# A change to a kernel

A Trainium2 kernel in raw Bass. Each change is traced through the code before it is run; then its result is given, and at the end why.

## The inputs

From the reference program:

~~~python
kernel_name = 'mk_rec_standalone_d1_rec_r8_7b5d07'
_drawn_inputs = setup_inputs
def setup_inputs(seed: int=0):
    np.random.seed(seed)
    _w = jnp.asarray
    def _rec_inputs():
        import jax
        import jax.numpy as jnp
        _rk = jax.random.key(seed)
        r_padded_embeddings = -0.000161372 + 0.999968 * jax.random.normal(jax.random.fold_in(_rk, 1), (512, 200, 128), jnp.float32)
        r_lengths = jax.random.randint(jax.random.fold_in(_rk, 2), (512,), 1, 200, jnp.int32)
        return (r_padded_embeddings, r_lengths)
    r_padded_embeddings, r_lengths = _rec_inputs()
    def _L0_rec_setup():
        import jax, jax.numpy as jnp
        import numpy as np
        LN_EPS = 1e-05
        key = jax.random.key(seed)
        k1, k2, k3 = jax.random.split(key, 3)
        B, L, D = (512, 200, 128)
        padded_embeddings = jax.random.normal(k1, (B, L, D), dtype=jnp.float32)
        lengths = jnp.maximum(jax.random.randint(k2, (B,), 0, L), 1).astype(jnp.int64)
        w_att = jax.random.normal(k3, (D,), dtype=jnp.float32) * (1.0 / np.sqrt(D))
        b_att = jnp.zeros((1,), dtype=jnp.float32)
        ln_gamma = jnp.ones((D,), dtype=jnp.float32)
        ln_beta = jnp.zeros((D,), dtype=jnp.float32)
        return {'padded_embeddings': padded_embeddings, 'lengths': lengths, 'w_att': w_att, 'b_att': b_att, 'ln_gamma': ln_gamma, 'ln_beta': ln_beta}
    _L0_rec_all = _L0_rec_setup()
    _L0_rec_in = {k: v for k, v in _L0_rec_all.items() if k in ('w_att', 'b_att', 'ln_gamma', 'ln_beta')}
    del _L0_rec_all
    return {'r_padded_embeddings': r_padded_embeddings, 'r_lengths': r_lengths, 'L0_rec_w_att': _L0_rec_in['w_att'], 'L0_rec_b_att': _L0_rec_in['b_att'], 'L0_rec_ln_gamma': _L0_rec_in['ln_gamma'], 'L0_rec_ln_beta': _L0_rec_in['ln_beta']}
def setup_inputs(seed=0):
    import zlib
    import numpy as np
    out = dict(_drawn_inputs(seed))
    spreads = {'L0_rec_ln_gamma': (1.0, 0.2), 'L0_rec_ln_beta': (0.0, 0.1)}
    factors = {}
    for name, (base, spread) in spreads.items():
        noise = np.random.default_rng([zlib.crc32(name.encode()), seed]).standard_normal(out[name].shape)
        drawn = base * np.exp(spread * noise) if base else spread * noise
        out[name] = jnp.asarray(drawn.astype(out[name].dtype))
    for name, factor in factors.items():
        out[name] = (out[name] * factor).astype(out[name].dtype)
    return out
~~~

## The kernel

This version passes the check below.

~~~python
from contextlib import ExitStack
import concourse.bass as bass
from concourse import mybir
ALU = mybir.AluOpType
ACT = mybir.ActivationFunctionType
AX_X = mybir.AxisListType.X
F32 = mybir.dt.float32
I32 = mybir.dt.int32
P = 128
LN_EPS = 1e-5
MASKED = -3.0e38
def attention_pool_layernorm(nc, x, lengths, w_att, b_att, ln_gamma, ln_beta, out):
    B, L, D = x.shape
    SEGS = 8
    ROWS = L // SEGS
    TB = P // SEGS
    TILES = B // TB
    PB = 2 * TB
    GROUPS = P // PB
    SLOTS = 2 * GROUPS
    ROUNDS = TILES // SLOTS
    BUFS = 4
    QUAD = 32
    LAST, LAST_ROUND = TILES - 1, ROUNDS - 1
    LAST_PAIR = TILES // 2 - 1
    FIRST_LOADS = ((0, 8), (8, 17), (17, ROWS))
    LOADS = ((0, ROWS),)
    LAST_LOADS = ((0, 8), (8, 17), (17, 22), (22, ROWS))
    POOL_PARTS = ((3, 8), (8, 12))
    POOL_FIRST, POOL_ROWS = 3, 9
    DVE_SPREAD = 9
    HEAD = 6
    def tile(g, i):
        return SLOTS * g + i
    def pair_of(g, i):
        return GROUPS * g + i // 2
    def since(g, i, n):
        return not isinstance(g, int) or tile(g, i) >= n
    def is_first(g, i):
        return isinstance(g, int) and tile(g, i) == 0
    def is_last(g, i):
        return isinstance(g, int) and tile(g, i) == LAST
    def loads_of(g, i):
        return FIRST_LOADS if is_first(g, i) else LAST_LOADS if is_last(g, i) else LOADS
    def load_with(g, i, j):
        return [k for k, (lo, hi) in enumerate(loads_of(g, i)) if lo <= j < hi][0]
    DVE_ROWS = [j for j in range(ROWS) if not POOL_PARTS[0][0] <= j < POOL_PARTS[-1][1]]
    def each_tile(eng, step):
        for t in range(HEAD):
            step(0, t)
        with eng.Fori(0, LAST_ROUND) as g:
            for i in range(HEAD, HEAD + SLOTS):
                step(g, i)
        for i in range(HEAD, SLOTS):
            step(LAST_ROUND, i)
    assert L % SEGS == 0 and D == P and PB == 32 and TILES % SLOTS == 0 and SLOTS % BUFS == 0
    x_tiles = x.rearrange("(t b) (s j) d -> t (b s) (j d)", b=TB, s=SEGS)
    out_rounds = out.rearrange("(g p) d -> p g d", p=P)
    len_tiles = lengths.rearrange("(t b) -> t b", b=TB)
    with ExitStack() as ctx:
        def sb(name, shape, dt=F32):
            return ctx.enter_context(nc.sbuf_tensor(name, shape, dt))
        def psum(name, shape):
            return ctx.enter_context(nc.psum_tensor(name, shape, F32))
        def sem(name):
            return ctx.enter_context(nc.semaphore(name))
        xs = [sb(f"x_slot{s}", [P, ROWS, D]) for s in range(SLOTS)]
        ones = sb("ones", [1, P])
        rows_in = sb("rows_in", [1, 3 * D + 1])
        w_rep = sb("w_rep", [P, D])
        rest_rep = sb("rest_rep", [P, 2 * D + 1])
        gamma_rep, beta_rep, b_rep = rest_rep[:, 0:D], rest_rep[:, D:2 * D], rest_rep[:, 2 * D:2 * D + 1]
        ident = sb("ident", [P, P])
        sel = sb("sel", [P, 3 * TB])
        fold = sb("fold", [P, PB])
        len_i = sb("len_i", [TILES, TB], I32)
        len_f = sb("len_f", [TILES, TB])
        len_off = sb("len_off", [TILES, TB])
        len_end = sb("len_end", [TILES, TB])
        len_exp = sb("len_exp", [TILES, TB, SEGS])
        pos = sb("pos", [P, ROWS])
        is_pad = sb("is_pad", [P, TILES, ROWS])
        dve_prods = sb("dve_prods", [P, 2, ROWS - POOL_ROWS, D])
        pool_prods = sb("pool_prods", [P, 2, POOL_ROWS, D])
        scores = sb("scores", [P, BUFS, ROWS])
        masked = sb("masked", [P, BUFS, ROWS])
        seg_max = sb("seg_max", [P, 2, QUAD])
        turned = sb("turned", [P, 2, QUAD])
        neg_batch_max = sb("neg_batch_max", [P, 2, QUAD // SEGS])
        neg_max = sb("neg_max", [P, 2, QUAD])
        probs = sb("probs", [P, BUFS, ROWS])
        seg_sum = sb("seg_sum", [P, BUFS])
        weights = sb("weights", [P, BUFS, ROWS, PB])
        partial = sb("partial", [P, 2, D])
        raw = sb("raw", [P, ROUNDS, D])
        stats = sb("stats", [P, 6])
        mean_var = sb("mean_var", [P, 2])
        var = sb("var", [P, ROUNDS])
        eps_z2 = sb("eps_z2", [P, ROUNDS])
        std = sb("std", [P, ROUNDS])
        rstd = sb("rstd", [P, ROUNDS])
        scaled = sb("scaled", [P, ROUNDS, D])
        result = sb("result", [P, ROUNDS, D])
        vec_ps = psum("vec_ps", [P, 512])
        w_ps, gamma_ps = vec_ps[:, 0:D], vec_ps[:, D:2 * D]
        penalty = psum("penalty", [P, 2 * 512])[:, :].rearrange("p (t j) -> p t j", t=TILES)[:, :, 0:ROWS]
        partial_ps = [psum(f"partial_ps{k}", [P, 512]) for k in range(2)]
        raw_ps = psum("raw_ps", [P, 512])
        z_ps = psum("z_ps", [P, 512])
        len_ps = raw_ps[:, 0:TILES]
        w_landed = sem("w_landed")
        len_landed = sem("len_landed")
        rest_landed = sem("rest_landed")
        ones_made = sem("ones_made")
        select_step = sem("select_step")
        consts_made = sem("consts_made")
        zeros_written = sem("zeros_written")
        setup_step = sem("setup_step")
        len_exp_ready = sem("len_exp_ready")
        len_p_ready = sem("len_p_ready")
        w_ps_ready = sem("w_ps_ready")
        w_rep_ready = sem("w_rep_ready")
        rest_ps_ready = sem("rest_ps_ready")
        rest_rep_ready = sem("rest_rep_ready")
        x_landed = [sem(f"x_landed{s}") for s in range(SLOTS)]
        x_first_landed = [sem(f"x_first_landed{k}") for k in range(1, len(FIRST_LOADS))]
        x_end_landed = [sem(f"x_end_landed{k}") for k in range(1, len(LAST_LOADS))]
        dve_scores = sem("dve_scores")
        prods_ready = sem("prods_ready")
        act_scores = sem("act_scores")
        masked_ready = sem("masked_ready")
        seg_max_ready = sem("seg_max_ready")
        turned_ready = sem("turned_ready")
        batch_max_ready = sem("batch_max_ready")
        neg_max_ready = sem("neg_max_ready")
        probs_ready = sem("probs_ready")
        weights_ready = sem("weights_ready")
        end_weights_ready = sem("end_weights_ready")
        tiles_summed = sem("tiles_summed")
        partial_copied = sem("partial_copied")
        raw_summed = sem("raw_summed")
        z_summed = sem("z_summed")
        raw_copied = sem("raw_copied")
        stats_ready = sem("stats_ready")
        mean_var_ready = sem("mean_var_ready")
        eps_z2_ready = sem("eps_z2_ready")
        std_ready = sem("std_ready")
        rstd_ready = sem("rstd_ready")
        var_ready = sem("var_ready")
        scaled_ready = sem("scaled_ready")
        result_ready = sem("result_ready")
        out_written = sem("out_written")
        def row_vector(v):
            return v.rearrange("(o d) -> o d", o=1)
        def wait_landed(eng, g, i, k):
            if k == 0:
                eng.wait_ge(x_landed[i % SLOTS], 16 * (g + i // SLOTS + 1))
            else:
                eng.wait_ge((x_first_landed if is_first(g, i) else x_end_landed)[k - 1], 16)
        def of_round(buf, g):
            return buf[:, bass.ds(g, 1), :].rearrange("p o d -> p (o d)")
        block = ctx.enter_context(nc.Block())
        @block.sync
        def _(sp):
            def load(g, i):
                s = i % SLOTS
                for k, (lo, hi) in enumerate(loads_of(g, i)):
                    landed = x_landed[s] if k == 0 else (x_first_landed if is_first(g, i) else x_end_landed)[k - 1]
                    sp.dma_start(xs[s][:, lo:hi, :].rearrange("p j d -> p (j d)"),
                                 x_tiles[tile(g, i), :, lo * D:hi * D]).then_inc(landed, 16)
            for i in range(SLOTS):
                load(0, i)
            with sp.Fori(1, LAST_ROUND) as g:
                for i in range(SLOTS):
                    sp.wait_ge(tiles_summed, tile(g, i) - SLOTS + 1)
                    load(g, i)
            for i in range(SLOTS):
                sp.wait_ge(tiles_summed, tile(LAST_ROUND, i) - SLOTS + 1)
                load(LAST_ROUND, i)
            sp.wait_ge(result_ready, LAST_ROUND)
            sp.dma_start(out_rounds[:, 0:LAST_ROUND, :], result[:, 0:LAST_ROUND, :]).then_inc(out_written, 16)
            sp.wait_ge(result_ready, ROUNDS)
            sp.dma_start(out_rounds[:, LAST_ROUND, :], result[:, LAST_ROUND, :]).then_inc(out_written, 16)
            sp.wait_ge(out_written, 2 * 16)
        @block.gpsimd
        def _(pool):
            pool.memset(ident[:, :], 1.0).then_inc(select_step, 1)
            pool.memset(sel[:, :], 1.0).then_inc(select_step, 1)
            pool.wait_ge(select_step, 2)
            pool.affine_select(out=ident[:, :], in_=ident[:, :], compare_op=ALU.is_equal, fill=0.0, base=0,
                               pattern=[[-1, P]], channel_multiplier=1).then_inc(consts_made, 1)
            pool.affine_select(out=sel[:, :], in_=sel[:, :], compare_op=ALU.is_ge, fill=0.0, base=SEGS * TB,
                               pattern=[[-SEGS, 3 * TB]], channel_multiplier=1).then_inc(select_step, 1)
            pool.wait_ge(select_step, 3)
            pool.affine_select(out=sel[:, :], in_=sel[:, :], compare_op=ALU.is_ge, fill=0.0,
                               base=SEGS - 1 - SEGS * TB,
                               pattern=[[SEGS, 3 * TB]], channel_multiplier=-1).then_inc(consts_made, 1)
            pool.iota(pos[:, :], pattern=[[1, ROWS]], base=0, channel_multiplier=ROWS,
                      allow_small_or_imprecise_dtypes=True).then_inc(consts_made, 1)
            pool.iota(len_off[:, :], pattern=[[L, TB]], base=0, channel_multiplier=0,
                      allow_small_or_imprecise_dtypes=True).then_inc(consts_made, 1)
            pool.memset(seg_max[:, :, :], 0.0).then_inc(zeros_written, 1)
            for b in range(BUFS):
                other = (1 - b % 2) * TB
                pool.memset(weights[:, b, :, other:other + TB], 0.0).then_inc(zeros_written, 1)
            pool.wait_ge(consts_made, 4)
            pool.wait_ge(zeros_written, 1 + BUFS)
            pool.wait_ge(w_rep_ready, 1)
            def multiply(g, i):
                if since(g, i, 2):
                    pool.wait_ge(act_scores, tile(g, i) - 1)
                waited = -1
                for lo, hi in POOL_PARTS:
                    k = load_with(g, i, hi - 1)
                    if k > waited:
                        wait_landed(pool, g, i, k)
                        waited = k
                    pool.tensor_tensor(pool_prods[:, i % 2, lo - POOL_FIRST:hi - POOL_FIRST, :],
                                       xs[i % SLOTS][:, lo:hi, :],
                                       w_rep[:, :].unsqueeze(1).to_broadcast([P, hi - lo, D]),
                                       ALU.mult).then_inc(prods_ready, 1)
            def spread(g, i, lo=0, hi=ROWS):
                b, half = i % BUFS, i % 2
                pool.wait_ge(probs_ready, tile(g, i) + 1)
                if since(g, i, BUFS):
                    pool.wait_ge(tiles_summed, tile(g, i) - BUFS + 1)
                pool.tensor_tensor(
                    weights[:, b, lo:hi, half * TB:(half + 1) * TB],
                    probs[:, b, lo:hi].unsqueeze(2).to_broadcast([P, hi - lo, TB]),
                    sel[:, TB:2 * TB].unsqueeze(1).to_broadcast([P, hi - lo, TB]),
                    ALU.mult).then_inc(weights_ready, 1)
            def step(g, i):
                multiply(g, i)
                if since(g, i, 2):
                    spread(g, i - 2)
            each_tile(pool, step)
            spread(LAST_ROUND, SLOTS - 2)
            spread(LAST_ROUND, SLOTS - 1, lo=0, hi=DVE_SPREAD)
        @block.scalar
        def _(act):
            act.dma_start(rows_in[:, 0:D], row_vector(w_att)).then_inc(w_landed, 16)
            act.dma_start(len_i[:, :], len_tiles).then_inc(len_landed, 16)
            act.dma_start(rows_in[:, D:2 * D], row_vector(ln_gamma)).then_inc(rest_landed, 16)
            act.dma_start(rows_in[:, 2 * D:3 * D], row_vector(ln_beta)).then_inc(rest_landed, 16)
            act.dma_start(rows_in[:, 3 * D:3 * D + 1], row_vector(b_att)).then_inc(rest_landed, 16)
            act.wait_ge(w_ps_ready, 1)
            act.copy(w_rep[:, :], z_ps[:, 0:D]).then_inc(w_rep_ready, 1)
            act.wait_ge(rest_ps_ready, 1)
            act.copy(rest_rep[:, :], z_ps[:, D:3 * D + 1]).then_inc(rest_rep_ready, 1)
            def sum_row(g, i, j):
                prods = pool_prods[:, i % 2, j - POOL_FIRST, :]
                done = act.activation(prods, prods, ACT.Copy, accum_out=scores[:, i % BUFS, j:j + 1])
                if j == POOL_PARTS[-1][1] - 1:
                    done.then_inc(act_scores, 1)
            def exponentials(g, i, chain):
                b = i % BUFS
                if since(g, i, BUFS):
                    act.wait_ge(z_summed, pair_of(g, i) - 1)
                act.wait_ge(neg_max_ready, chain + 1)
                act.activation(probs[:, b, :], masked[:, b, :], ACT.Exp, bias=neg_max[:, i // 2 % 2, i % 2:i % 2 + 1],
                               accum_out=seg_sum[:, b:b + 1]).then_inc(probs_ready, 1)
            def copy_partial(g, i):
                half = i // 2 % 2
                act.wait_ge(tiles_summed, tile(g, i) + 2)
                act.copy(partial[:, half, :], partial_ps[half][:, 0:D]).then_inc(partial_copied, 1)
            def square_z(g):
                act.wait_ge(z_summed, GROUPS * (g + 1))
                act.activation(eps_z2[:, bass.ds(g, 1)], z_ps[:, 0:1], ACT.Square,
                               scale=LN_EPS ** 0.5).then_inc(eps_z2_ready, 1)
            def step(g, i):
                if since(g, i, BUFS):
                    act.wait_ge(masked_ready, pair_of(g, i) - 1)
                for n, (lo, hi) in enumerate(POOL_PARTS):
                    act.wait_ge(prods_ready, 2 * tile(g, i) + n + 1)
                    for j in range(lo, hi):
                        sum_row(g, i, j)
                    if n == 0 and is_last(g, i):
                        exponentials(g, i - 1, LAST_PAIR)
                    elif n == 0 and since(g, i, 2) and i % 2 == 0:
                        exponentials(g, i - 2, pair_of(g, i) - 1)
                        exponentials(g, i - 1, pair_of(g, i) - 1)
                if since(g, i, 4) and i % 2 == 0:
                    copy_partial(g, i - 4)
                if since(g, i, SLOTS) and i % SLOTS == 3:
                    square_z(g + i // SLOTS - 1)
            each_tile(act, step)
            copy_partial(LAST_ROUND, SLOTS - 4)
            exponentials(LAST_ROUND, SLOTS - 1, LAST_PAIR + 1)
            def deviation(g):
                act.wait_ge(eps_z2_ready, g + 1)
                if g == LAST_ROUND:
                    act.wait_ge(mean_var_ready, ROUNDS)
                    variance = mean_var[:, 1:2]
                else:
                    act.wait_ge(var_ready, g + 1)
                    variance = var[:, g:g + 1]
                act.activation(std[:, g:g + 1], variance, ACT.Sqrt,
                               bias=eps_z2[:, g:g + 1]).then_inc(std_ready, 1)
            for g in range(LAST_ROUND):
                deviation(g)
            square_z(LAST_ROUND)
            copy_partial(LAST_ROUND, SLOTS - 2)
            deviation(LAST_ROUND)
        @block.tensor
        def _(pe):
            pe.wait_ge(ones_made, 1)
            pe.wait_ge(w_landed, 16)
            pe.matmul(z_ps[:, 0:D], ones[:, :], rows_in[:, 0:D], start=True, stop=True)
            pe.matmul(w_ps, ones[:, :], rows_in[:, 0:D], start=True, stop=True).then_inc(w_ps_ready, 1)
            pe.wait_ge(rest_landed, 3 * 16)
            pe.wait_ge(w_rep_ready, 1)
            pe.matmul(z_ps[:, D:3 * D + 1], ones[:, :], rows_in[:, D:3 * D + 1],
                      start=True, stop=True).then_inc(rest_ps_ready, 1)
            pe.wait_ge(consts_made, 4)
            pe.wait_ge(len_exp_ready, 1)
            pe.matmul(len_ps, len_exp[:, :, :].rearrange("t b s -> t (b s)"),
                      ident[0:TILES, 0:TILES], start=True, stop=True).then_inc(len_p_ready, 1)
            def weighted_sums(g, i):
                half, b = i % 2, i % BUFS
                into = partial_ps[i // 2 % 2]
                if half == 0 and since(g, i, BUFS):
                    pe.wait_ge(partial_copied, pair_of(g, i) - 1)
                pe.wait_ge(weights_ready, tile(g, i) + 1)
                for j in range(ROWS):
                    if is_last(g, i) and j == DVE_SPREAD:
                        pe.wait_ge(end_weights_ready, 1)
                    m = half * ROWS + j
                    q = m % GROUPS
                    done = pe.matmul(into[PB * q:PB * (q + 1), 0:D], weights[:, b, j, :],
                                     xs[i % SLOTS][:, j, :],
                                     start=(m < GROUPS), stop=(m >= 2 * ROWS - GROUPS))
                done.then_inc(tiles_summed, 1)
            def sum_z(g, i):
                q, b = i // 2 % GROUPS, i % BUFS
                rows = slice(PB * q, PB * (q + 1))
                if q == 0 and since(g, i, SLOTS):
                    pe.wait_ge(eps_z2_ready, g + i // SLOTS)
                pe.wait_ge(probs_ready, tile(g, i) + 2)
                pe.matmul(z_ps[rows, 0:1], sel[:, TB:3 * TB], seg_sum[:, b:b + 1], start=True, stop=False)
                pe.matmul(z_ps[rows, 0:1], sel[:, 0:2 * TB], seg_sum[:, b + 1:b + 2],
                          start=False, stop=True).then_inc(z_summed, 1)
            def fold_groups(g, i):
                q = i // 2 % GROUPS
                if q == 0 and since(g, i, SLOTS):
                    pe.wait_ge(raw_copied, g + i // SLOTS)
                pe.wait_ge(partial_copied, pair_of(g, i) + 1)
                pe.matmul(raw_ps[PB * q:PB * (q + 1), 0:D], fold[:, :], partial[:, i // 2 % 2, :],
                          start=True, stop=True).then_inc(raw_summed, 1)
            def step(g, i):
                if is_last(g, i):
                    sum_z(g, i - 1)
                weighted_sums(g, i)
                if i % 2 == 1 and not is_last(g, i):
                    sum_z(g, i - 1)
                if i % 2 == 0 and since(g, i, 2):
                    fold_groups(g, i - 2)
            each_tile(pe, step)
            fold_groups(LAST_ROUND, SLOTS - 2)
        @block.vector
        def _(dve):
            def expand_lengths():
                dve.wait_ge(len_landed, 16)
                dve.tensor_copy(len_f[:, :], len_i[:, :]).then_inc(setup_step, 1)
                dve.wait_ge(setup_step, 2)
                dve.tensor_tensor(len_end[:, :], len_f[:, :], len_off[:, :], ALU.add).then_inc(setup_step, 1)
                dve.wait_ge(setup_step, 3)
                dve.tensor_copy(len_exp[:, :, :],
                                len_end[:, :].unsqueeze(2).to_broadcast([TILES, TB, SEGS])).then_inc(len_exp_ready, 1)
            def make_penalty():
                dve.wait_ge(len_p_ready, 1)
                dve.tensor_tensor(is_pad[:, :, :], pos[:, :].unsqueeze(1).to_broadcast([P, TILES, ROWS]),
                                  len_ps.unsqueeze(2).to_broadcast([P, TILES, ROWS]),
                                  ALU.is_ge).then_inc(setup_step, 1)
                dve.wait_ge(setup_step, 4)
                dve.wait_ge(rest_rep_ready, 1)
                dve.tensor_copy(gamma_ps, gamma_rep).then_inc(setup_step, 1)
                dve.tensor_scalar(penalty, is_pad[:, :, :], MASKED, b_rep,
                                  ALU.mult, ALU.add).then_inc(setup_step, 1)
                dve.wait_ge(setup_step, 6)
            def score_rows(g, i, lo, hi):
                waited = max([load_with(g, i, j) for j in DVE_ROWS[:lo]], default=-1)
                for n, j in list(enumerate(DVE_ROWS))[lo:hi]:
                    k = load_with(g, i, j)
                    if k > waited:
                        wait_landed(dve, g, i, k)
                        waited = k
                    done = dve.tensor_tensor_reduce(dve_prods[:, i % 2, n, :], xs[i % SLOTS][:, j, :],
                                                    w_ps, 1.0, 0.0, ALU.mult, ALU.add,
                                                    scores[:, i % BUFS, j:j + 1])
                    if j == DVE_ROWS[-1]:
                        done.then_inc(dve_scores, 1)
            def mask(c, g, i, n):
                b = i % BUFS
                dve.wait_ge(dve_scores, tile(g, i) + n)
                dve.wait_ge(act_scores, tile(g, i) + n)
                dve.tensor_tensor(masked[:, b:b + n, :], scores[:, b:b + n, :], penalty[:, bass.ds(tile(g, i), n), :],
                                  ALU.add).then_inc(masked_ready, 1)
            def segment_max(c, g, i, n):
                b, h, v = i % BUFS, i % 2, i // 2 % 2
                dve.wait_ge(masked_ready, c + 1)
                dve.tensor_reduce(seg_max[:, v, h:h + n], masked[:, b:b + n, :], AX_X,
                                  ALU.max).then_inc(seg_max_ready, 1)
            def turn(c, g, i, n):
                v = i // 2 % 2
                dve.wait_ge(seg_max_ready, c + 1)
                dve.transpose(turned[:, v, :], seg_max[:, v, :]).then_inc(turned_ready, 1)
            def across_segments(c, g, i, n):
                v = i // 2 % 2
                dve.wait_ge(turned_ready, c + 1)
                dve.tensor_reduce(neg_batch_max[:, v, :], turned[:, v, :].rearrange("p (b s) -> p b s", s=SEGS),
                                  AX_X, ALU.max, negate=True).then_inc(batch_max_ready, 1)
            def turn_back(c, g, i, n):
                v = i // 2 % 2
                dve.wait_ge(batch_max_ready, c + 1)
                dve.transpose(neg_max[:, v, :].rearrange("p (b s) -> p b s", s=SEGS),
                              neg_batch_max[:, v, :].unsqueeze(2).to_broadcast([P, QUAD // SEGS, SEGS])
                              ).then_inc(neg_max_ready, 1)
            CHAIN = (mask, segment_max, turn, across_segments, turn_back)
            def read_raw(g):
                dve.wait_ge(raw_summed, GROUPS * (g + 1))
                dve.bn_stats(stats[:, :], raw_ps[:, 0:D]).then_inc(stats_ready, 1)
            def moments(g):
                dve.bn_aggr(mean_var[:, :], stats[:, :]).then_inc(mean_var_ready, 1)
            def centre(g, r, gamma):
                dve.wait_ge(mean_var_ready, g + 1)
                dve.scalar_tensor_tensor(of_round(scaled, g), r, mean_var[:, 0:1], gamma,
                                         ALU.subtract, ALU.mult).then_inc(scaled_ready, 1)
            def reciprocals(lo, hi):
                dve.wait_ge(std_ready, hi)
                dve.reciprocal(rstd[:, lo:hi], std[:, lo:hi]).then_inc(rstd_ready, 1)
            def normalise(g):
                dve.wait_ge(rstd_ready, 1 if g < LAST_ROUND else 2)
                dve.wait_ge(scaled_ready, g + 1)
                dve.scalar_tensor_tensor(result[:, g, :], scaled[:, g, :], rstd[:, g:g + 1], beta_rep,
                                         ALU.mult, ALU.add).then_inc(result_ready, 1)
            dve.memset(ones[:, :], 1.0).then_inc(ones_made, 1)
            dve.wait_ge(consts_made, 4)
            dve.tensor_reduce(fold[:, :], ident[:, :].rearrange("p (q c) -> p c q", q=GROUPS), AX_X,
                              ALU.add).then_inc(setup_step, 1)
            dve.wait_ge(w_ps_ready, 1)
            CHAIN_AT = 5
            def step(g, i):
                links = ()
                if is_last(g, i):
                    links, c, first, n = CHAIN, LAST_PAIR, i - 1, 1
                elif i % 2 == 0 and since(g, i, 2):
                    links, c, first, n = CHAIN, pair_of(g, i) - 1, i - 2, 2
                score_rows(g, i, 0, CHAIN_AT)
                for m, link in enumerate(links):
                    link(c, g, first, n)
                    score_rows(g, i, CHAIN_AT + m, CHAIN_AT + m + 1)
                done, s = g + i // SLOTS - 1, i % SLOTS
                score_rows(g, i, CHAIN_AT + len(links), len(DVE_ROWS) - 1)
                if since(g, i, SLOTS) and s == 5:
                    dve.wait_ge(stats_ready, done + 1)
                score_rows(g, i, len(DVE_ROWS) - 1, len(DVE_ROWS))
                if since(g, i, SLOTS) and s == 4:
                    read_raw(done)
                    dve.tensor_copy(of_round(raw, done), raw_ps[:, 0:D]).then_inc(raw_copied, 1)
                if since(g, i, SLOTS) and s == 5:
                    moments(done)
                    dve.wait_ge(mean_var_ready, done + 1)
                    dve.tensor_copy(var[:, bass.ds(done, 1)], mean_var[:, 1:2]).then_inc(var_ready, 1)
                    dve.wait_ge(raw_copied, done + 1)
                    centre(done, of_round(raw, done), gamma_ps)
                if isinstance(g, int) and tile(g, i) == 0:
                    expand_lengths()
                if isinstance(g, int) and tile(g, i) == 1:
                    make_penalty()
                    dve.wait_ge(zeros_written, 1)
            each_tile(dve, step)
            for link in CHAIN:
                link(LAST_PAIR + 1, LAST_ROUND, SLOTS - 1, 1)
            dve.wait_ge(probs_ready, TILES)
            dve.wait_ge(tiles_summed, LAST - BUFS + 1)
            b, half = LAST % BUFS, LAST % 2
            dve.tensor_tensor(
                weights[:, b, DVE_SPREAD:ROWS, half * TB:(half + 1) * TB],
                probs[:, b, DVE_SPREAD:ROWS].unsqueeze(2).to_broadcast([P, ROWS - DVE_SPREAD, TB]),
                sel[:, TB:2 * TB].unsqueeze(1).to_broadcast([P, ROWS - DVE_SPREAD, TB]),
                ALU.mult).then_inc(end_weights_ready, 1)
            reciprocals(0, LAST_ROUND)
            for g in range(LAST_ROUND):
                normalise(g)
            g = LAST_ROUND
            read_raw(g)
            dve.wait_ge(stats_ready, ROUNDS)
            moments(g)
            dve.wait_ge(scaled_ready, LAST_ROUND)
            centre(g, raw_ps[:, 0:D], gamma_rep)
            reciprocals(g, ROUNDS)
            normalise(g)
_INS = ['r_padded_embeddings', 'r_lengths', 'L0_rec_w_att', 'L0_rec_b_att', 'L0_rec_ln_gamma', 'L0_rec_ln_beta']
def kernel(**inputs):
    import numpy as _np
    import concourse.bacc as _bacc
    from concourse import mybir as _mybir
    from concourse.bass_utils import run_bass_kernel_spmd as _run
    nc = _bacc.Bacc("TRN2", target_bir_lowering=False, num_devices=1)
    arrays, args = {}, []
    for name in _INS:
        a = _np.ascontiguousarray(inputs[name])
        arrays[f"in_{name}_dram"] = a
        args.append(nc.dram_tensor(f"in_{name}_dram", a.shape, _mybir.dt.from_np(a.dtype), kind="ExternalInput").ap())
    B, _, D = inputs['r_padded_embeddings'].shape
    args.append(nc.dram_tensor("out_dram", (B, D), _mybir.dt.float32, kind="ExternalOutput").ap())
    attention_pool_layernorm(nc, *args)
    r = _run(nc, [arrays], core_ids=[0])
    return r.results[0]["out_dram"]
~~~

## The check

Each version is built for the chip and then run in the instruction-level simulator with its race detector on. The run must end, and the outputs must be finite and agree with the reference within bounds. A version can fail by a data race, a semaphore race, a deadlock, NaN or inf, wrong values, a read of memory that it has not written, or a refusal by the build. The simulator fills memory that was never written with NaN and refuses most reads of bytes that still belong to an earlier tile.

## Change 1, to the kernel above

~~~diff
--- before.py
+++ after.py
@@ -25,10 +25,12 @@
     LAST_PAIR = TILES // 2 - 1
     FIRST_LOADS = ((0, 8), (8, 17), (17, ROWS))
     LOADS = ((0, ROWS),)
-    LAST_LOADS = ((0, 8), (8, 17), (17, 22), (22, ROWS))
+    LATE_LOADS = ((0, 12), (12, ROWS))
+    LAST_LOADS = ((0, 9), (9, 17), (17, 22), (22, ROWS))
     POOL_PARTS = ((3, 8), (8, 12))
+    LAST_POOL_PARTS = ((3, 9),)
     POOL_FIRST, POOL_ROWS = 3, 9
-    DVE_SPREAD = 9
+    END_SPREADS = ((0, 5), (5, 14), (14, ROWS))
     HEAD = 6
     def tile(g, i):
         return SLOTS * g + i
@@ -40,11 +42,18 @@
         return isinstance(g, int) and tile(g, i) == 0
     def is_last(g, i):
         return isinstance(g, int) and tile(g, i) == LAST
+    def is_late(g, i):
+        return isinstance(g, int) and tile(g, i) == LAST - 1
     def loads_of(g, i):
-        return FIRST_LOADS if is_first(g, i) else LAST_LOADS if is_last(g, i) else LOADS
+        return (FIRST_LOADS if is_first(g, i) else LAST_LOADS if is_last(g, i) else
+                LATE_LOADS if is_late(g, i) else LOADS)
+    def pool_parts_of(g, i):
+        return LAST_POOL_PARTS if is_last(g, i) else POOL_PARTS
+    def dve_rows_of(g, i):
+        parts = pool_parts_of(g, i)
+        return [j for j in range(ROWS) if not parts[0][0] <= j < parts[-1][1]]
     def load_with(g, i, j):
         return [k for k, (lo, hi) in enumerate(loads_of(g, i)) if lo <= j < hi][0]
-    DVE_ROWS = [j for j in range(ROWS) if not POOL_PARTS[0][0] <= j < POOL_PARTS[-1][1]]
     def each_tile(eng, step):
         for t in range(HEAD):
             step(0, t)
@@ -80,7 +89,7 @@
         len_exp = sb("len_exp", [TILES, TB, SEGS])
         pos = sb("pos", [P, ROWS])
         is_pad = sb("is_pad", [P, TILES, ROWS])
-        dve_prods = sb("dve_prods", [P, 2, ROWS - POOL_ROWS, D])
+        dve_prods = sb("dve_prods", [P, 2, len(dve_rows_of(LAST_ROUND, SLOTS - 1)), D])
         pool_prods = sb("pool_prods", [P, 2, POOL_ROWS, D])
         scores = sb("scores", [P, BUFS, ROWS])
         masked = sb("masked", [P, BUFS, ROWS])
@@ -124,7 +133,11 @@
         rest_rep_ready = sem("rest_rep_ready")
         x_landed = [sem(f"x_landed{s}") for s in range(SLOTS)]
         x_first_landed = [sem(f"x_first_landed{k}") for k in range(1, len(FIRST_LOADS))]
+        x_late_landed = [sem(f"x_late_landed{k}") for k in range(1, len(LATE_LOADS))]
         x_end_landed = [sem(f"x_end_landed{k}") for k in range(1, len(LAST_LOADS))]
+        is_pad_ready = sem("is_pad_ready")
+        penalty_ready = sem("penalty_ready")
+        gamma_ps_ready = sem("gamma_ps_ready")
         dve_scores = sem("dve_scores")
         prods_ready = sem("prods_ready")
         act_scores = sem("act_scores")
@@ -152,11 +165,12 @@
         out_written = sem("out_written")
         def row_vector(v):
             return v.rearrange("(o d) -> o d", o=1)
+        def landed_of(g, i, k):
+            if k == 0:
+                return x_landed[i % SLOTS]
+            return (x_first_landed if is_first(g, i) else x_late_landed if is_late(g, i) else x_end_landed)[k - 1]
         def wait_landed(eng, g, i, k):
-            if k == 0:
-                eng.wait_ge(x_landed[i % SLOTS], 16 * (g + i // SLOTS + 1))
-            else:
-                eng.wait_ge((x_first_landed if is_first(g, i) else x_end_landed)[k - 1], 16)
+            eng.wait_ge(landed_of(g, i, k), 16 * (g + i // SLOTS + 1) if k == 0 else 16)
         def of_round(buf, g):
             return buf[:, bass.ds(g, 1), :].rearrange("p o d -> p (o d)")
         block = ctx.enter_context(nc.Block())
@@ -165,9 +179,8 @@
             def load(g, i):
                 s = i % SLOTS
                 for k, (lo, hi) in enumerate(loads_of(g, i)):
-                    landed = x_landed[s] if k == 0 else (x_first_landed if is_first(g, i) else x_end_landed)[k - 1]
                     sp.dma_start(xs[s][:, lo:hi, :].rearrange("p j d -> p (j d)"),
-                                 x_tiles[tile(g, i), :, lo * D:hi * D]).then_inc(landed, 16)
+                                 x_tiles[tile(g, i), :, lo * D:hi * D]).then_inc(landed_of(g, i, k), 16)
             for i in range(SLOTS):
                 load(0, i)
             with sp.Fori(1, LAST_ROUND) as g:
@@ -210,7 +223,7 @@
                 if since(g, i, 2):
                     pool.wait_ge(act_scores, tile(g, i) - 1)
                 waited = -1
-                for lo, hi in POOL_PARTS:
+                for lo, hi in pool_parts_of(g, i):
                     k = load_with(g, i, hi - 1)
                     if k > waited:
                         wait_landed(pool, g, i, k)
@@ -219,23 +232,24 @@
                                        xs[i % SLOTS][:, lo:hi, :],
                                        w_rep[:, :].unsqueeze(1).to_broadcast([P, hi - lo, D]),
                                        ALU.mult).then_inc(prods_ready, 1)
-            def spread(g, i, lo=0, hi=ROWS):
+            def spread(g, i):
                 b, half = i % BUFS, i % 2
                 pool.wait_ge(probs_ready, tile(g, i) + 1)
                 if since(g, i, BUFS):
                     pool.wait_ge(tiles_summed, tile(g, i) - BUFS + 1)
                 pool.tensor_tensor(
-                    weights[:, b, lo:hi, half * TB:(half + 1) * TB],
-                    probs[:, b, lo:hi].unsqueeze(2).to_broadcast([P, hi - lo, TB]),
-                    sel[:, TB:2 * TB].unsqueeze(1).to_broadcast([P, hi - lo, TB]),
+                    weights[:, b, :, half * TB:(half + 1) * TB],
+                    probs[:, b, :].unsqueeze(2).to_broadcast([P, ROWS, TB]),
+                    sel[:, TB:2 * TB].unsqueeze(1).to_broadcast([P, ROWS, TB]),
                     ALU.mult).then_inc(weights_ready, 1)
             def step(g, i):
                 multiply(g, i)
-                if since(g, i, 2):
+                if since(g, i, 3) and not is_last(g, i):
+                    spread(g, i - 3)
+                if is_late(g, i) or is_last(g, i):
                     spread(g, i - 2)
             each_tile(pool, step)
             spread(LAST_ROUND, SLOTS - 2)
-            spread(LAST_ROUND, SLOTS - 1, lo=0, hi=DVE_SPREAD)
         @block.scalar
         def _(act):
             act.dma_start(rows_in[:, 0:D], row_vector(w_att)).then_inc(w_landed, 16)
@@ -245,12 +259,10 @@
             act.dma_start(rows_in[:, 3 * D:3 * D + 1], row_vector(b_att)).then_inc(rest_landed, 16)
             act.wait_ge(w_ps_ready, 1)
             act.copy(w_rep[:, :], z_ps[:, 0:D]).then_inc(w_rep_ready, 1)
-            act.wait_ge(rest_ps_ready, 1)
-            act.copy(rest_rep[:, :], z_ps[:, D:3 * D + 1]).then_inc(rest_rep_ready, 1)
             def sum_row(g, i, j):
                 prods = pool_prods[:, i % 2, j - POOL_FIRST, :]
                 done = act.activation(prods, prods, ACT.Copy, accum_out=scores[:, i % BUFS, j:j + 1])
-                if j == POOL_PARTS[-1][1] - 1:
+                if j == pool_parts_of(g, i)[-1][1] - 1:
                     done.then_inc(act_scores, 1)
             def exponentials(g, i, chain):
                 b = i % BUFS
@@ -259,6 +271,12 @@
                 act.wait_ge(neg_max_ready, chain + 1)
                 act.activation(probs[:, b, :], masked[:, b, :], ACT.Exp, bias=neg_max[:, i // 2 % 2, i % 2:i % 2 + 1],
                                accum_out=seg_sum[:, b:b + 1]).then_inc(probs_ready, 1)
+            def add_penalty():
+                act.wait_ge(is_pad_ready, 1)
+                act.activation(penalty, is_pad[:, :, :], ACT.Identity, bias=b_rep, scale=MASKED).then_inc(penalty_ready, 1)
+            def copy_raw(g):
+                act.wait_ge(stats_ready, g + 1)
+                act.copy(of_round(raw, g), raw_ps[:, 0:D]).then_inc(raw_copied, 1)
             def copy_partial(g, i):
                 half = i // 2 % 2
                 act.wait_ge(tiles_summed, tile(g, i) + 2)
@@ -270,20 +288,28 @@
             def step(g, i):
                 if since(g, i, BUFS):
                     act.wait_ge(masked_ready, pair_of(g, i) - 1)
-                for n, (lo, hi) in enumerate(POOL_PARTS):
+                for n, (lo, hi) in enumerate(pool_parts_of(g, i)):
                     act.wait_ge(prods_ready, 2 * tile(g, i) + n + 1)
                     for j in range(lo, hi):
                         sum_row(g, i, j)
+                    if n == 0 and is_first(g, i):
+                        act.wait_ge(rest_ps_ready, 1)
+                        act.copy(rest_rep[:, :], z_ps[:, D:3 * D + 1]).then_inc(rest_rep_ready, 1)
                     if n == 0 and is_last(g, i):
                         exponentials(g, i - 1, LAST_PAIR)
                     elif n == 0 and since(g, i, 2) and i % 2 == 0:
                         exponentials(g, i - 2, pair_of(g, i) - 1)
                         exponentials(g, i - 1, pair_of(g, i) - 1)
-                if since(g, i, 4) and i % 2 == 0:
-                    copy_partial(g, i - 4)
+                    elif n == 0 and since(g, i, 5) and i % 2 == 1:
+                        copy_partial(g, i - 5)
+                if is_first(g, i):
+                    add_penalty()
                 if since(g, i, SLOTS) and i % SLOTS == 3:
                     square_z(g + i // SLOTS - 1)
+                if since(g, i, SLOTS) and i % SLOTS == 4:
+                    copy_raw(g + i // SLOTS - 1)
             each_tile(act, step)
+            copy_partial(LAST_ROUND, SLOTS - 6)
             copy_partial(LAST_ROUND, SLOTS - 4)
             exponentials(LAST_ROUND, SLOTS - 1, LAST_PAIR + 1)
             def deviation(g):
@@ -320,10 +346,13 @@
                 into = partial_ps[i // 2 % 2]
                 if half == 0 and since(g, i, BUFS):
                     pe.wait_ge(partial_copied, pair_of(g, i) - 1)
-                pe.wait_ge(weights_ready, tile(g, i) + 1)
+                if not is_last(g, i):
+                    pe.wait_ge(weights_ready, tile(g, i) + 1)
                 for j in range(ROWS):
-                    if is_last(g, i) and j == DVE_SPREAD:
-                        pe.wait_ge(end_weights_ready, 1)
+                    if is_last(g, i):
+                        for n, (lo, hi) in enumerate(END_SPREADS):
+                            if j == lo:
+                                pe.wait_ge(end_weights_ready, n + 1)
                     m = half * ROWS + j
                     q = m % GROUPS
                     done = pe.matmul(into[PB * q:PB * (q + 1), 0:D], weights[:, b, j, :],
@@ -366,20 +395,17 @@
                 dve.wait_ge(setup_step, 3)
                 dve.tensor_copy(len_exp[:, :, :],
                                 len_end[:, :].unsqueeze(2).to_broadcast([TILES, TB, SEGS])).then_inc(len_exp_ready, 1)
-            def make_penalty():
+            def find_padding():
                 dve.wait_ge(len_p_ready, 1)
                 dve.tensor_tensor(is_pad[:, :, :], pos[:, :].unsqueeze(1).to_broadcast([P, TILES, ROWS]),
                                   len_ps.unsqueeze(2).to_broadcast([P, TILES, ROWS]),
-                                  ALU.is_ge).then_inc(setup_step, 1)
-                dve.wait_ge(setup_step, 4)
+                                  ALU.is_ge).then_inc(is_pad_ready, 1)
                 dve.wait_ge(rest_rep_ready, 1)
-                dve.tensor_copy(gamma_ps, gamma_rep).then_inc(setup_step, 1)
-                dve.tensor_scalar(penalty, is_pad[:, :, :], MASKED, b_rep,
-                                  ALU.mult, ALU.add).then_inc(setup_step, 1)
-                dve.wait_ge(setup_step, 6)
+                dve.tensor_copy(gamma_ps, gamma_rep).then_inc(gamma_ps_ready, 1)
             def score_rows(g, i, lo, hi):
-                waited = max([load_with(g, i, j) for j in DVE_ROWS[:lo]], default=-1)
-                for n, j in list(enumerate(DVE_ROWS))[lo:hi]:
+                rows = dve_rows_of(g, i)
+                waited = max([load_with(g, i, j) for j in rows[:lo]], default=-1)
+                for n, j in list(enumerate(rows))[lo:hi]:
                     k = load_with(g, i, j)
                     if k > waited:
                         wait_landed(dve, g, i, k)
@@ -387,7 +413,7 @@
                     done = dve.tensor_tensor_reduce(dve_prods[:, i % 2, n, :], xs[i % SLOTS][:, j, :],
                                                     w_ps, 1.0, 0.0, ALU.mult, ALU.add,
                                                     scores[:, i % BUFS, j:j + 1])
-                    if j == DVE_ROWS[-1]:
+                    if j == rows[-1]:
                         done.then_inc(dve_scores, 1)
             def mask(c, g, i, n):
                 b = i % BUFS
@@ -438,7 +464,7 @@
             dve.tensor_reduce(fold[:, :], ident[:, :].rearrange("p (q c) -> p c q", q=GROUPS), AX_X,
                               ALU.add).then_inc(setup_step, 1)
             dve.wait_ge(w_ps_ready, 1)
-            CHAIN_AT = 5
+            CHAIN_AT = 6
             def step(g, i):
                 links = ()
                 if is_last(g, i):
@@ -449,24 +475,28 @@
                 for m, link in enumerate(links):
                     link(c, g, first, n)
                     score_rows(g, i, CHAIN_AT + m, CHAIN_AT + m + 1)
-                done, s = g + i // SLOTS - 1, i % SLOTS
-                score_rows(g, i, CHAIN_AT + len(links), len(DVE_ROWS) - 1)
-                if since(g, i, SLOTS) and s == 5:
+                done, s, last_row = g + i // SLOTS - 1, i % SLOTS, len(dve_rows_of(g, i)) - 1
+                in_rounds = since(g, i, SLOTS)
+                score_rows(g, i, CHAIN_AT + len(links), last_row - 1)
+                if in_rounds and s == 5:
                     dve.wait_ge(stats_ready, done + 1)
-                score_rows(g, i, len(DVE_ROWS) - 1, len(DVE_ROWS))
-                if since(g, i, SLOTS) and s == 4:
-                    read_raw(done)
-                    dve.tensor_copy(of_round(raw, done), raw_ps[:, 0:D]).then_inc(raw_copied, 1)
-                if since(g, i, SLOTS) and s == 5:
+                score_rows(g, i, last_row - 1, last_row)
+                if in_rounds and s == 5:
                     moments(done)
                     dve.wait_ge(mean_var_ready, done + 1)
+                score_rows(g, i, last_row, last_row + 1)
+                if in_rounds and s == 4:
+                    read_raw(done)
+                if in_rounds and s == 5:
                     dve.tensor_copy(var[:, bass.ds(done, 1)], mean_var[:, 1:2]).then_inc(var_ready, 1)
                     dve.wait_ge(raw_copied, done + 1)
                     centre(done, of_round(raw, done), gamma_ps)
-                if isinstance(g, int) and tile(g, i) == 0:
+                if is_first(g, i):
                     expand_lengths()
+                    find_padding()
                 if isinstance(g, int) and tile(g, i) == 1:
-                    make_penalty()
+                    dve.wait_ge(penalty_ready, 1)
+                    dve.wait_ge(gamma_ps_ready, 1)
                     dve.wait_ge(zeros_written, 1)
             each_tile(dve, step)
             for link in CHAIN:
@@ -474,11 +504,12 @@
             dve.wait_ge(probs_ready, TILES)
             dve.wait_ge(tiles_summed, LAST - BUFS + 1)
             b, half = LAST % BUFS, LAST % 2
-            dve.tensor_tensor(
-                weights[:, b, DVE_SPREAD:ROWS, half * TB:(half + 1) * TB],
-                probs[:, b, DVE_SPREAD:ROWS].unsqueeze(2).to_broadcast([P, ROWS - DVE_SPREAD, TB]),
-                sel[:, TB:2 * TB].unsqueeze(1).to_broadcast([P, ROWS - DVE_SPREAD, TB]),
-                ALU.mult).then_inc(end_weights_ready, 1)
+            for lo, hi in END_SPREADS:
+                dve.tensor_tensor(
+                    weights[:, b, lo:hi, half * TB:(half + 1) * TB],
+                    probs[:, b, lo:hi].unsqueeze(2).to_broadcast([P, hi - lo, TB]),
+                    sel[:, TB:2 * TB].unsqueeze(1).to_broadcast([P, hi - lo, TB]),
+                    ALU.mult).then_inc(end_weights_ready, 1)
             reciprocals(0, LAST_ROUND)
             for g in range(LAST_ROUND):
                 normalise(g)
~~~

### Trace

1. Hunks in order.
- Constants: `LATE_LOADS`, new `LAST_LOADS`, `LAST_POOL_PARTS`, `END_SPREADS`; helpers `is_late`, `pool_parts_of`, `dve_rows_of`.
- `dve_prods` grows to 19 rows. New semaphores are `x_late_landed`, `is_pad_ready`, `penalty_ready` and `gamma_ps_ready`; `landed_of` picks the load semaphore.
- Pool: `spread` lags by 3 tiles, and the tail drops tile 31.
- ACT: the `rest_rep` copy moves into step 0. `add_penalty` and `copy_raw` are new, and `copy_partial` moves to odd tiles.
- PE: tile 31 waits on `end_weights_ready` 1, 2, 3.
- DVE: `find_padding` replaces `make_penalty`, `CHAIN_AT` is 6, `moments` comes a row earlier, the raw copy leaves, and there are three end spreads.

2. Shapes. TILES=32, ROWS=25, ROUNDS=4. Tile 31 gives Pool rows 3..8 (6 rows) and DVE 0..2 and 9..24, 19 rows, equal to the new `dve_prods` size. The growth is 3072 bytes on a total near 161 KB, far below 208 KiB. Pool's single part (3,9) ends at row 8, inside load (0,9), so k=0. Tile 30 has both Pool parts inside (0,12).

3. Loads. Tile 30 is issued as `load(3, 6)` with int g, so `is_late` holds there and in the tails of Pool, DVE and ACT. `x_landed[6]` reaches 64 = 16*(3+0+1). DVE crosses to k=1 at row 12 and waits on `x_late_landed`. PE reads those rows only after the weights, which follow the scores.

4. Pool spreads. Tile 3 spreads 0, tile 4 spreads 1, and so on; tile 29 spreads 26, tile 30 spreads 27 and 28, tile 31 spreads 29, the tail 30. That gives 31 increments, and PE waits `tile + 1` up to 31. In the first loop trip, `spread(g, 3)` waits `tiles_summed >= 0`, which is met. `spread(28)` in step 30 needs `probs_ready` 29, from ACT step 30 after `prods_ready` 61, which `multiply(30)` has already given.

5. Do the `copy_partial` trips cover all 16 pairs? Step 5 copies pair 0; loop steps i=7,9,11,13 copy pairs 1..4, then 5..8, then 9..12; step 31 takes the `is_last` branch and copies none. The tails copy `SLOTS - 6` (13), `SLOTS - 4` (14) and `SLOTS - 2` (15). All 16 are present in order.

6. Does PE block ACT at the end? PE step 28 stops in `fold_groups(26)` for `partial_copied` 14, which ACT gives after step 31. ACT step 31 needs `z_summed` 14, and pair 13's sum was issued in PE step 27. The tail copy needs `tiles_summed` 28, also given. Mid-run, PE step t needs ACT step t+3, which needs only `tiles_summed` t. No cycle arises.

7. Raw path. In tile 8r+4 DVE runs `read_raw`, incrementing `stats_ready` to r; ACT's `copy_raw` waits for that, so the two readers of the `raw_ps` bank are ordered. PE's `fold_groups(8r)` waits `raw_copied` r. ACT's step 8r+4 needs nothing from PE past tile 8r, and DVE's `raw_summed` 4r comes from PE step 8r. `centre` waits `raw_copied`. `moments` still follows a `stats_ready` wait, and the `var` copy follows `mean_var_ready`.

8. End spreads. DVE waits `probs_ready` 32 and `tiles_summed` 28, so buffer 3's previous user, tile 27, is consumed. The ranges (0,5), (5,14), (14,25) cover all 25 rows, and PE meets each boundary with its own count.

9. DVE scratch reuse. Step 2 rewrites half 0 of `dve_prods` before its first chain wait. The new `dve.wait_ge(gamma_ps_ready, 1)` at tile 1 is on an instruction behind tile 0's rows in a FIFO engine. Later reuses lie behind chain waits. Scores rows 9..11 of tile 31 were ACT's in tile 27; the mask in step 28 waited `act_scores` 28.

10. Start-up liveness. ACT step 0: sums, `rest_ps_ready`, the `rest_rep` copy, sums, then `add_penalty`. DVE increments `is_pad_ready` before waiting `rest_rep_ready`; PE's length matmul needs only `w_rep_ready`, `rest_landed`, `consts_made` and `len_exp_ready`. Nothing hangs. The `z_ps` read precedes `sum_z` through `probs_ready`.

11. `penalty` is fp32 in two PSUM banks, and ACT may write fp32 there. The value is `MASKED*is_pad + b`: either b or about -3e38, finite as before. DVE waits `penalty_ready` before the first mask.

12. Who writes `b_rep` before its new reader? It is a column of `rest_rep`, written by `act.copy(rest_rep[:, :], ...).then_inc(rest_rep_ready, 1)`. The reader was DVE, behind `dve.wait_ge(rest_rep_ready, 1)`; now it is ACT in `add_penalty`, whose only wait is `act.wait_ge(is_pad_ready, 1)`. Does that wait imply the copy's completion? DVE's `is_pad` instruction precedes DVE's own `rest_rep_ready` wait, and its inputs are `pos` and `len_ps`. The chain behind `len_ps` reaches `w_rep_ready`, which ACT raised before the rest copy. So it does not.

13. Is it closed another way? Between copy and reader stand `prods_ready` 2 (Pool never waits on the rest copy) and four `sum_row` activations. No ACT wait in between names anything issued after the copy. The Trainium skill's page "VectorE: DVE Perf Modes" says a same-engine read-after-write is not made safe by program order; it reports stale reads for a ScalarE operand too and says the compiler wants a semaphore. It also reports that one intervening op removed the DVE staleness in measurement, so the four sums may hide it in silicon. They are not an ordering, though. Elsewhere the kernel takes the wait even at distance: `deviation` waits `eps_z2_ready`, which ACT itself raises.

14. Weighing. Counts, liveness, banks and spaces close. One access is left open: ACT's read of `b_rep` after ACT's own write, with no semaphore between them. Since the bias would most likely be read correctly in simulation, the forecast is a report by the race detector on `rest_rep`. The doubt is whether the detector counts the intervening activations as enough.

Verdict before the run: it fails with a data race (chance of passing: 24 in 100).

### Result

The version failed with a data race.

~~~text
RaceCondition: Single-core race (core 0)
READ(rest_rep) without proper synchronization with prior op WRITE(rest_rep) which is Activation instruction #12, but this READ is only synchronized with Activation instructions through #6.
Prior Instruction I-352 : ACT TensorCopy wait:S[rest_ps_ready]>=1 out=[dt.float32@rest_rep_set:[[257, 128], [1, 257]]] in=[dt.float32@z_ps_set+128:[[512, 128], [1, 257]]]  update:S[rest_rep_ready]++1
Current Instruction I-359 : ACT Activation wait:S[is_pad_ready]>=1 out=[dt.float32@penalty_set:[[1024, 128], [32, 32], [1, 25]]] in=[dt.float32@is_pad_set:[[800, 128], [1, 800]], dt.float32@rest_rep_set+256:[[257, 128], [1, 1]], -300000000000000000000000000000000000000, 0] func=ActivationFunctionType.Identity  update:S[penalty_ready]++1
~~~

## Trying a fix

Steps 12 and 13 found it: I-352, Activation instruction #12, is the `rest_rep` copy, and I-359 is `add_penalty` reading `b_rep`, column 256. Its `is_pad_ready` wait orders it only through #6. The repair supplies ACT's wait on `rest_rep_ready`.

~~~diff
--- before.py
+++ after.py
@@ -273,4 +273,5 @@
                                accum_out=seg_sum[:, b:b + 1]).then_inc(probs_ready, 1)
             def add_penalty():
+                act.wait_ge(rest_rep_ready, 1)
                 act.wait_ge(is_pad_ready, 1)
                 act.activation(penalty, is_pad[:, :, :], ACT.Identity, bias=b_rep, scale=MASKED).then_inc(penalty_ready, 1)
~~~

Only the copy raises `rest_rep_ready`, to 1, and it is issued in ACT step 0 before `add_penalty`, so the wait is met and orders the read of `b_rep` after the write. No count or space changes, and no cycle arises. The remaining risk is a later fault hidden by this early stop, around `copy_raw`, the lagged spreads or the reuse of `dve_prods`; recounting those orders shows none. Chance of passing: 87 in 100.

The patched version failed with a data race.

~~~text
RaceCondition: Single-core race (core 0)
WRITE(neg_max) without proper synchronization with prior op READ(neg_max) which is Activation instruction #343, but this WRITE is only synchronized with Activation instructions through #342.
Prior Instruction I-689 : ACT Activation wait:S[neg_max_ready]>=16 out=[dt.float32@probs_set+50:[[100, 128], [1, 25]], dt.float32@seg_sum_set+2:[[4, 128], [1, 1]]] in=[dt.float32@masked_set+50:[[100, 128], [1, 25]], dt.float32@neg_max_set+32:[[64, 128], [1, 1]], 1, 0] func=ActivationFunctionType.Exp  update:S[probs_ready]++1
Current Instruction I-1710 : DVE StreamTranspose wait:S[batch_max_ready]>=17 out=[dt.float32@neg_max_set+32:[[64, 128], [1, 32]]] in=[dt.float32@neg_batch_max_set+4:[[8, 128], [1, 4], [0, 8]]]  update:S[neg_max_ready]++1
~~~

### A second try, on top of the first

The first fault is gone; one that it hid now shows. I-689, Activation #343, is `exponentials(g, i - 1, LAST_PAIR)` in ACT step 31: it reads tile 30's column of `neg_max`, half 1, offset 32. I-1710 is the tail chain's `turn_back` for tile 31, which rewrites that whole half, since tiles 30 and 31 share it. Its ACT order comes from `mask`, which waits `act_scores` 32. Before, that count came from row 11, in the second Pool part, after the exponential. `LAST_POOL_PARTS = ((3, 9),)` set the race off: row 8 raises 32 in the only part, before the exponential, hence #342. DVE must know that tile 30's exponential is done: `probs_ready` 31, its own increment. A wait before the tail chain supplies that and keeps ACT's order. In steady state `act_scores` still covers exponentials from earlier ACT steps.

~~~diff
--- before.py
+++ after.py
@@ -501,4 +501,5 @@
                     dve.wait_ge(zeros_written, 1)
             each_tile(dve, step)
+            dve.wait_ge(probs_ready, TILES - 1)
             for link in CHAIN:
                 link(LAST_PAIR + 1, LAST_ROUND, SLOTS - 1, 1)
~~~

ACT gives `probs_ready` 31 after `neg_max_ready` 16, from DVE step 31, and `z_summed` 14, from PE step 27, so no cycle arises. Increment 32 needs `neg_max_ready` 17, raised after the new wait, so no semaphore race follows. `TILES - 1` is 31, and no buffer grows. The report came in the tail, so what could still hide a fault is late work such as the end spreads, the last fold and the normalisation, and their waits recount cleanly. Chance of passing: 91 in 100.

The patched version passed the check.

The run confirms that both races are gone from the simulator; the patched version was not run on a chip. Each hunk is tested: the first by the change of message, the second by the pass. The patch cures the second fault, but adds more order than needed. It gives up the overlap of `mask`, `segment_max`, `turn` and `across_segments` for tile 31 with tile 30's exponential. By the code, the same wait just before `turn_back` would do. The first try's list of remaining risks left out the `neg_max` reuse, where the second race was.

## Why change 1 failed

The rule that decides the first fault is that a read on ACT after ACT's own write needs a wait or an explicit drain between them; the message reports the missing synchronization, and the skill page on VectorE perf modes says that program order does not make a same-engine read-after-write safe. That page measured stale ScalarE operands for consecutive instructions, and says one intervening DVE op removed the DVE staleness. Here four `sum_row` activations intervene, so harm on a chip is unclear (not run). In the passing kernel DVE was the reader, behind its own wait.

The second fault has another rule: a write may follow another engine's read only behind an increment that comes at or after that read. In the passing kernel the last `act_scores` increment came after tile 30's exponential and so protected `neg_max`, though no line named that.

The trace in hindsight. Steps 12 and 13 decided the first fault. The result settles step 14's doubt: four intervening activations do not count as an ordering.

Step 14 is false: "One access is left open". A second one was open, on `neg_max`, and the first try's run reported it. The trace followed the new Pool part through shapes and loads in step 2, but never asked what the moved `act_scores` increment used to cover. The rewrite puts the same maxima in column 0, the one that tile 30's exponential reads, so a comparison of outputs would be unlikely to show this race. The patched version waits for `probs_ready` 31, which is tile 30's exponential.

To carry over. When a read moves to the engine that wrote the operand, check that one of its waits reaches an increment raised by that write or ordered after its completion. When a split sequence loses a part, list which later instruction carried the increment and what reads it used to cover.
